# A change to a kernel

A Trainium2 kernel in raw Bass. Each change is traced through the code before it is run; then its result is given, and at the end why.

## The inputs

The reference program's inputs, by name, type and shape:

~~~text
dense_ctx: float32 [512, 16]
ids: int32 [512, 39]
tbl_0: float32 [12500, 16]
tbl_1: float32 [12500, 16]
tbl_2: float32 [1000, 16]
tbl_3: float32 [12500, 16]
tbl_4: float32 [1000, 16]
tbl_5: float32 [125000, 16]
tbl_6: float32 [12500, 16]
tbl_7: float32 [1250, 16]
tbl_8: float32 [1250, 16]
tbl_9: float32 [12500, 16]
tbl_10: float32 [1250, 16]
tbl_11: float32 [125000, 16]
tbl_12: float32 [12500, 16]
tbl_13: float32 [1000, 16]
tbl_14: float32 [1250, 16]
tbl_15: float32 [1250, 16]
tbl_16: float32 [1250, 16]
tbl_17: float32 [12500, 16]
tbl_18: float32 [12500, 16]
tbl_19: float32 [125000, 16]
tbl_20: float32 [125000, 16]
tbl_21: float32 [1000, 16]
tbl_22: float32 [12500, 16]
tbl_23: float32 [12500, 16]
tbl_24: float32 [1000, 16]
tbl_25: float32 [1000, 16]
tbl_26: float32 [1250, 16]
tbl_27: float32 [125000, 16]
tbl_28: float32 [1250, 16]
tbl_29: float32 [1000, 16]
tbl_30: float32 [1250, 16]
tbl_31: float32 [1250, 16]
tbl_32: float32 [1250, 16]
tbl_33: float32 [1250, 16]
tbl_34: float32 [1000, 16]
tbl_35: float32 [125000, 16]
tbl_36: float32 [1000, 16]
tbl_37: float32 [1000, 16]
tbl_38: float32 [125000, 16]
W_top1: float32 [208, 512]
b_top1: float32 [512]
W_top2: float32 [512, 256]
b_top2: float32 [256]
W_top3: float32 [256, 1]
L0_rec_W0: float32 [1521, 128]
L0_rec_W1: float32 [2496, 128]
~~~

## The kernel

This version passes the check below. Lines that stand in the diff are not repeated here, as marked.

~~~python
from contextlib import ExitStack
import numpy as np
import concourse.bass as bass
from concourse import mybir
ALU = mybir.AluOpType
ACT = mybir.ActivationFunctionType
AX = mybir.AxisListType
F32 = mybir.dt.float32
F32R = mybir.dt.float32r
I32 = mybir.dt.int32
U32 = mybir.dt.uint32
P = 128
B = 512
# ... lines 14 to 27 stand in the diff
FR = F + 1
QUADS = 4
T0 = 7
DUOS = [[0, 1], [2, 3], [4, 5], [6]]
ND = len(DUOS)
G = 5
T1 = G * QUADS
SPREAD = [0, 3]
WIDE = [1, 2, 4]
SPREAD_FROM = [0, 4, 32, 12]
WIDE_FROM = [[8, 16], [28, 35], [20, 24]]
WHOLE = 2
VT = (G - 1) * QUADS
VG = G - 1
# ... lines 42 to 47 stand in the diff
    return n // G * VG + n % G + (n % G < WHOLE)
def slot1(g):
    return QUADS * (VG if g == WHOLE else g - (g > WHOLE))
def rows_of(f):
    return [2 * QUADS * (f - STEP * q) + 2 * q for q in range(QUADS) if 0 <= f - STEP * q < 2 * STEP]
def pairs():
    order = [(f, f) for f in range(F)] + [(i, j) for i in range(F) for j in range(i + 1, F)]
    return [order[P * t:P * t + P] for t in range(T0)]
def build(nc, ids, base, table, select, w0a, w0b, mix, w1, wt1, bt1, wt2, bt2, wt3, dense, out):
    with ExitStack() as ctx:
        def sb(name, shape, dt=F32):
            return ctx.enter_context(nc.sbuf_tensor(name, shape, dt))
        def ps(name, shape):
# ... lines 61 to 71 stand in the diff
        w0 = sb("w0", [P, T0, P])
        mix_sb = sb("mix_sb", [P, T0, F])
        w1_sb = sb("w1_sb", [P, T1, P])
        w1_hi = sb("w1_hi", [P, VT, P], F32R)
        w1_lo = sb("w1_lo", [P, VT, P], F32R)
        squares = sb("squares", [P, RING0, 2, N])
        z = sb("z", [P, RING, QUADS, N])
        z_hi = sb("z_hi", [P, RING, QUADS, N], F32R)
        z_lo = sb("z_lo", [P, RING, QUADS, N], F32R)
        staging = z[:, :, :, :].rearrange("p r a n -> p (r a n)")
        select_in = staging[:, 0:(T0 + len(SPREAD)) * P]
        w0b_sb = staging[:, (T0 + len(SPREAD)) * P:(2 * T0 + len(SPREAD)) * P]
        h = sb("h", [P, 2, N])
        direct = sb("direct", [HALF, N])
        cur1 = sb("cur1", [P, N])
        feat_a = sb("feat_a", [P, B])
        feat_b = sb("feat_b", [HALF + DENSE, B])
        wt1a_sb = sb("wt1a_sb", [P, M1])
        wt1b_sb = sb("wt1b_sb", [HALF + DENSE, M1])
        wt2_sb = sb("wt2_sb", [P, M1 // P, M2])
        wt3_sb = sb("wt3_sb", [P, M2 // P])
        bt1_sb = sb("bt1_sb", [P, M1 // P])
        bt2_sb = sb("bt2_sb", [P, M2 // P])
        y_sb = sb("y_sb", [1, B])
        spread = ps("spread", [P, QUADS, N])
# ... lines 97 to 108 stand in the diff
        mix_in = sem("mix_in")
        w1_in = sem("w1_in")
        mlp_in = sem("mlp_in")
        rows_ready = sem("rows_ready")
        select_ready = sem("select_ready")
        w0_ready = sem("w0_ready")
        mixed = sem("mixed")
        w1_hi_ready = sem("w1_hi_ready")
        w1_lo_ready = sem("w1_lo_ready")
        gathered = [sem(f"gathered_{b}") for b in range(BUFS)]
        found_hi_done = sem("found_hi_done")
        found_lo_done = sem("found_lo_done")
        rows_out = [sem(f"rows_out_{b}") for b in range(BUFS)]
        placed = [sem(f"placed_{b}") for b in range(BUFS)]
        filler_in = sem("filler_in")
        wide_in = [sem(f"wide_in_{i}") for i in range(len(WIDE))]
        summed = sem("summed")
        squared = sem("squared")
        contracted0 = sem("contracted0")
        h_ready = sem("h_ready")
        evicted0 = sem("evicted0")
        reduced0 = sem("reduced0")
        spread_done = sem("spread_done")
        multiplied = sem("multiplied")
        hi_done = sem("hi_done")
        lo_done = sem("lo_done")
        contracted1_hi = sem("contracted1_hi")
        contracted1 = sem("contracted1")
        evicted1 = sem("evicted1")
        reduced1 = sem("reduced1")
        hid1_done = sem("hid1_done")
        hid1_relu = sem("hid1_relu")
        hid2_done = sem("hid2_done")
        hid2_relu = sem("hid2_relu")
        y_done = sem("y_done")
        y_ready = sem("y_ready")
# ... lines 145 to 175 stand in the diff
                    sp.wait_ge(multiplied, G * (c - BUFS + 1))
                lay_out(c)
                if c >= BUFS:
                    sp.wait_ge(spread_done, len(SPREAD) * (c - BUFS + 1))
# ... lines 180 to 204 stand in the diff
        @block.gpsimd
        def _(pool):
            pool.wait_ge(rows_ready, 1)
# ... lines 208 to 254 stand in the diff
                    act.wait_ge(contracted1, G * CHUNKS - 2)
                act.wait_ge(hid1_done, m + 1 + (M1 // P if batch == late else 0))
                nc.scalar.activation(hid1[m][:, batch], hid1_acc[m][:, batch], ACT.Relu,
                                     bias=bt1_sb[:, m:m + 1]).then_inc(hid1_relu, 1)
            def hid2_act(m, batch):
                act.wait_ge(hid2_done, m + 1 + (M2 // P if batch == late else 0))
                nc.scalar.activation(hid2[m][:, batch], hid2_acc[m][:, batch], ACT.Relu,
# ... lines 262 to 304 stand in the diff
            hid2_act(0, early)
            evict1(CHUNKS - 1)
            hid2_act(1, early)
            for m in range(M1 // P):
                hid1_act(m, late)
            for m in range(M2 // P):
                hid2_act(m, late)
            act.wait_ge(y_done, 2)
            nc.scalar.activation(y_sb[:, :], y_acc, ACT.Copy).then_inc(y_ready, 1)
# ... lines 314 to 371 stand in the diff
                    if n + 1 < G * CHUNKS:
                        multiply(n + 1)
                    if is_v(n):
# ... lines 375 to 399 stand in the diff
                for _ in range(count):
                    nc.tensor.matmul(acc[:, :], select_sb[:, 0, :],
# ... lines 402 to 451 stand in the diff
                cols = slice(m * P, m * P + P)
                if m == 0 and batch == early:
                    pe.wait_ge(mlp_in, 16 * 8)
                    pe.wait_ge(reduced0, CHUNKS)
                    pe.wait_ge(reduced1, CHUNKS - 1)
                    pe.wait_ge(squared, ND * CHUNKS)
# ... lines 458 to 464 stand in the diff
                                 start=True, stop=False)
                nc.tensor.matmul(hid1_acc[m][:, batch], wt1a_sb[:, cols], feat_a[:, batch],
                                 start=False, stop=True).then_inc(hid1_done, 1)
            def hid2_of(m, batch):
                if batch == late:
                    pe.wait_ge(hid2_relu, m + 1)
                for k in range(M1 // P):
                    if m == 0:
                        pe.wait_ge(hid1_relu, k + 1 + (M1 // P if batch == late else 0))
                    last = nc.tensor.matmul(hid2_acc[m][:, batch], wt2_sb[:, k, m * P:m * P + P], hid1[k][:, batch],
                                            start=(k == 0), stop=(k == M1 // P - 1))
                last.then_inc(hid2_done, 1)
            def y_of(batch):
                for k in range(M2 // P):
                    pe.wait_ge(hid2_relu, k + 1 + (M2 // P if batch == late else 0))
# ... lines 480 to 493 stand in the diff
            for d in range(ND):
# ... lines 495 to 531 stand in the diff
            pe.wait_ge(reduced1, CHUNKS)
            for m in range(M1 // P):
                hid1_of(m, late)
            y_of(early)
            for m in range(M2 // P):
                hid2_of(m, late)
            y_of(late)
# ... lines 539 to 550 stand in the diff
    mix = np.zeros((T0 * P, F), np.float32)
    for t, tile_pairs in enumerate(pairs()):
        for r, (i, j) in enumerate(tile_pairs, HALF if t == T0 - 1 else 0):
            w0a[t * P + r] = from_w0[i, j]
            if i != j:
                w0b[t * P + r] = from_w0[j, i]
            for f in (i, j):
                row = rows_of(f)[0]
                select[row:row + 2, t, r] = 1.0
                mix[t * P + r, f] = -1.0 if i != j else 2.0
    w1 = np.zeros((P, T1, P), np.float32)
    from_w1 = np.asarray(inputs["L0_rec_W1"]).reshape(F, HALF, P)
    for i, g in enumerate(SPREAD):
        for q in range(QUADS):
            for a in range(2):
                f = SPREAD_FROM[q] + 2 * i + a
                row = [r for r in rows_of(f) if r // 32 == q][0]
                select[row:row + 2, T0 + i, HALF * a:HALF * a + HALF] = 1.0
                w1[HALF * a:HALF * a + HALF, slot1(g) + q] = from_w1[f]
    spread_fields = {SPREAD_FROM[q] + k for q in range(QUADS) for k in range(2 * len(SPREAD))}
    for i, g in enumerate(WIDE):
        for a in range(2):
            for k in range(QUADS):
                f = WIDE_FROM[i][a] + k
                if f not in spread_fields:
                    w1[HALF * a:HALF * a + HALF, slot1(g) + k] = from_w1[f]
# ... lines 577 to 584 stand in the diff
        "w0b": by_tile(w0b).reshape(P, T0 * P),
        "mix": by_tile(mix),
        "w1": w1,
        "wt1": np.asarray(inputs["W_top1"]),
        "bt1": np.ascontiguousarray(np.asarray(inputs["b_top1"]).reshape(M1 // P, P).T),
        "wt2": np.ascontiguousarray(np.asarray(inputs["W_top2"]).reshape(M1 // P, P, M2).transpose(1, 0, 2)),
        "bt2": np.ascontiguousarray(np.asarray(inputs["b_top2"]).reshape(M2 // P, P).T),
        "wt3": np.ascontiguousarray(np.asarray(inputs["W_top3"]).reshape(M2 // P, P).T),
        "dense": np.ascontiguousarray(np.asarray(inputs["dense_ctx"]).T),
    }
def kernel(**inputs):
    import concourse.bacc as bacc
    from concourse.bass_utils import run_bass_kernel_spmd
    nc = bacc.Bacc("TRN2", target_bir_lowering=False, num_devices=1)
    arrays, args = {}, []
    for name, a in layout(inputs).items():
        arrays[f"in_{name}_dram"] = a
        args.append(nc.dram_tensor(f"in_{name}_dram", a.shape, mybir.dt.from_np(a.dtype), kind="ExternalInput").ap())
    args.append(nc.dram_tensor("out_0_dram", (1, B), F32, kind="ExternalOutput").ap())
    build(nc, *args)
    got = run_bass_kernel_spmd(nc, [arrays], core_ids=[0]).results[0]["out_0_dram"]
    return got.reshape(B, 1)
~~~

## The check

Each version is built for the chip and then run in the instruction-level simulator with its race detector on. The run must end, and the outputs must be finite and agree with the reference within bounds. A version can fail by a data race, a semaphore race, a deadlock, NaN or inf, wrong values, a read of memory that it has not written, or a refusal by the build. The simulator fills memory that was never written with NaN and refuses most reads of bytes that still belong to an earlier tile.

## Change 1, to the kernel above

~~~diff
--- before.py
+++ after.py
@@ -14,14 +14,15 @@
 F = 39
 D = 16
 HALF = 64
-CB = 32
-N = CB * D
-CHUNKS = B // CB
-SETS = 3
-GP = SETS * F
-SLOTS = -(-CB // SETS)
-GW = SLOTS * D
-SET_COLS = [GW, GW, N - 2 * GW]
+SIZES = [16, 16] + [32] * 15
+CHUNKS = len(SIZES)
+START = [sum(SIZES[:c]) for c in range(CHUNKS)]
+WIDTH = [size * D for size in SIZES]
+N = max(WIDTH)
+GP = 125
+SLOTS = [-(-F * size // GP) for size in SIZES]
+SLOT0 = [sum(SLOTS[:c]) for c in range(CHUNKS)]
+GW = max(SLOTS) * D
 DENSE = 16
 M1, M2 = 512, 256
 STEP = 8
@@ -42,6 +43,7 @@
 RING = 3
 RING0 = 2
 BUFS = 3
+LATE = range(1, 7)
 def is_v(n):
     return n % G != WHOLE
 def v_count(n):
@@ -61,11 +63,11 @@
             return ctx.enter_context(nc.psum_tensor(name, shape, F32))
         def sem(name):
             return ctx.enter_context(nc.semaphore(name))
-        ids_sb = sb("ids_sb", [GP, CHUNKS * SLOTS], I32)
-        base_sb = sb("base_sb", [GP, 1])
-        rows_sb = sb("rows_sb", [GP, CHUNKS * SLOTS], U32)
+        ids_sb = sb("ids_sb", [GP, sum(SLOTS)], I32)
+        base_sb = sb("base_sb", [GP, sum(SLOTS)], I32)
+        rows_sb = sb("rows_sb", [GP, sum(SLOTS)], U32)
         found = sb("found", [GP, BUFS, 3, GW])
-        x_rows = nc.dram_tensor("x_rows", (BUFS, 3, FR, N), F32, kind="Internal")
+        x_rows = nc.dram_tensor("x_rows", (BUFS, 3, FR * N), F32, kind="Internal")
         x_wide = sb("x_wide", [P, len(WIDE), QUADS * N])
         x_parts = sb("x_parts", [P, BUFS, N], F32R)
         select_sb = sb("select_sb", [P, T0 + len(SPREAD), P], F32R)
@@ -97,12 +99,12 @@
         sums = ps("sums", [P, 2, N])
         acc0 = ps("acc0", [P, N])
         acc1 = ps("acc1", [P, N])
-        hid1 = [z[:, 2, m, :] for m in range(M1 // P)]
-        hid2 = [z[:, 0, m, :] for m in range(M2 // P)]
+        hid1 = [z[:, 1, m, :] for m in range(M1 // P)]
+        hid2 = [z[:, 2, m, :] for m in range(M2 // P)]
         hid1_acc = [sums[:, 0, :], sums[:, 1, :], acc0[:, :], spread[:, 0, :]]
         hid2_acc = [spread[:, 1 + m, :] for m in range(M2 // P)]
         y_acc = spread[0:1, 3, :]
-        early, late = slice(0, B - CB), slice(B - CB, B)
+        early, late = slice(0, START[-1]), slice(START[-1], B)
         ids_in = sem("ids_in")
         select_in_done = sem("select_in_done")
         w0_in = sem("w0_in")
@@ -145,31 +147,33 @@
         out_done = sem("out_done")
         def uses(c):
             return c // BUFS + 1
+        def gathers(c):
+            return sum(SLOTS[c % BUFS:c + 1:BUFS])
         block = ctx.enter_context(nc.Block())
         @block.sync
         def _(sp):
             def lay_out(c):
-                b = c % BUFS
+                b, w = c % BUFS, SLOTS[c] * D
                 sp.wait_ge(found_lo_done, c + 1)
-                for s, w in enumerate(SET_COLS):
-                    start = x_rows[b, 0, 0, GW * s:GW * s + 1]
-                    sp.dma_start(bass.AP(start.tensor, start.offset, [[N, F], [FR * N, 3], [1, w]]),
-                                 found[F * s:F * s + F, b, :, 0:w]).then_inc(rows_out[b], 16)
+                start = x_rows[b, 0, 0:1]
+                sp.dma_start(bass.AP(start.tensor, start.offset, [[w, GP], [FR * N, 3], [1, w]]),
+                             found[:, b, :, 0:w]).then_inc(rows_out[b], 16)
             def place(c):
-                b = c % BUFS
-                sp.wait_ge(rows_out[b], 16 * SETS * uses(c))
+                b, w = c % BUFS, WIDTH[c]
+                sp.wait_ge(rows_out[b], 16 * uses(c))
                 for half in range(2):
-                    start = x_rows[b, half, 0, 0:1]
-                    sp.dma_start(x_parts[half:P:2, b, :].bitcast(F32),
-                                 bass.AP(start.tensor, start.offset, [[N, 2 * STEP], [STEP * N, QUADS], [1, N]])
+                    start = x_rows[b, half, 0:1]
+                    sp.dma_start(x_parts[half:P:2, b, 0:w].bitcast(F32),
+                                 bass.AP(start.tensor, start.offset, [[w, 2 * STEP], [STEP * w, QUADS], [1, w]])
                                  ).then_inc(placed[b], 16)
             def widen(c, i):
+                w = WIDTH[c]
                 if c:
                     sp.wait_ge(multiplied, G * (c - 1) + WIDE[i] + 1)
                 for a, f in enumerate(WIDE_FROM[i]):
-                    sp.dma_start(x_wide[HALF * a:HALF * a + HALF, i, :],
-                                 x_rows[c % BUFS, 2, f:f + QUADS, :].rearrange("f n -> (f n)").unsqueeze(0)
-                                 .to_broadcast([HALF, QUADS * N])).then_inc(wide_in[i], 16)
+                    sp.dma_start(x_wide[HALF * a:HALF * a + HALF, i, 0:QUADS * w],
+                                 x_rows[c % BUFS, 2, f * w:(f + QUADS) * w].unsqueeze(0)
+                                 .to_broadcast([HALF, QUADS * w])).then_inc(wide_in[i], 16)
             def bring(c):
                 if c >= BUFS:
                     sp.wait_ge(placed[c % BUFS], 32 * uses(c - BUFS))
@@ -180,25 +184,28 @@
                     sp.wait_ge(summed, ND * (c - BUFS + 1))
                 place(c)
             sp.dma_start(ids_sb[:, :], ids).then_inc(ids_in, 16)
-            sp.dma_start(w1_sb[:, :, :], w1).then_inc(w1_in, 16)
-            for dst, src in ((wt1a_sb[:, :], wt1[HALF:HALF + P, :]),
-                             (wt1b_sb[0:HALF, :], wt1[0:HALF, :]),
-                             (wt1b_sb[HALF:, :], wt1[HALF + P:, :]),
-                             (wt2_sb[:, :, :], wt2), (wt3_sb[:, :], wt3), (bt1_sb[:, :], bt1),
-                             (bt2_sb[:, :], bt2), (feat_b[HALF:, :], dense)):
-                sp.dma_start(dst, src).then_inc(mlp_in, 16)
-            sp.wait_ge(filler_in, 16)
+            sp.dma_start(w0[:, :, :], w0a).then_inc(w0_in, 16)
+            sp.dma_start(mix_sb[:, :, :], mix).then_inc(mix_in, 16)
+            sp.wait_ge(filler_in, 32)
             bring(0)
-            widen(0, 0)
-            widen(0, 1)
+            for i in range(len(WIDE)):
+                widen(0, i)
             bring(1)
-            widen(0, 2)
-            bring(2)
             for c in range(CHUNKS - 1):
-                for i in range(len(WIDE)):
-                    widen(c + 1, i)
-                if c + BUFS < CHUNKS:
-                    bring(c + BUFS)
+                widen(c + 1, 0)
+                widen(c + 1, 1)
+                if c + 2 < CHUNKS and c + 1 not in LATE:
+                    bring(c + 2)
+                widen(c + 1, 2)
+                if c + 2 < CHUNKS and c + 1 in LATE:
+                    bring(c + 2)
+                if c == 2:
+                    for dst, src in ((wt1a_sb[:, :], wt1[HALF:HALF + P, :]),
+                                     (wt1b_sb[0:HALF, :], wt1[0:HALF, :]),
+                                     (wt1b_sb[HALF:, :], wt1[HALF + P:, :]),
+                                     (wt2_sb[:, :, :], wt2), (wt3_sb[:, :], wt3), (bt1_sb[:, :], bt1),
+                                     (bt2_sb[:, :], bt2), (feat_b[HALF:, :], dense)):
+                        sp.dma_start(dst, src).then_inc(mlp_in, 16)
             sp.wait_ge(y_ready, 1)
             sp.dma_start(out, y_sb[:, :]).then_inc(out_done, 16)
             sp.wait_ge(out_done, 16)
@@ -208,47 +215,52 @@
             for c in range(CHUNKS):
                 b = c % BUFS
                 if c >= BUFS:
-                    pool.wait_ge(rows_out[b], 16 * SETS * uses(c - BUFS))
-                for s in range(SLOTS):
+                    pool.wait_ge(rows_out[b], 16 * uses(c - BUFS))
+                for s in range(SLOTS[c]):
+                    i = SLOT0[c] + s
                     pool.indirect_dma_start(
                         out=found[:, b, 2, s * D:s * D + D], out_offset=None, in_=table,
-                        in_offset=bass.IndirectOffsetOnAxis(ap=rows_sb[:, c * SLOTS + s:c * SLOTS + s + 1], axis=0)
+                        in_offset=bass.IndirectOffsetOnAxis(ap=rows_sb[:, i:i + 1], axis=0)
                     ).then_inc(gathered[b], 16)
         @block.scalar
         def _(act):
             def split(c):
-                b = c % BUFS
-                act.wait_ge(gathered[b], 16 * SLOTS * uses(c))
-                nc.scalar.activation(found[:, b, 0, :].bitcast(F32R), found[:, b, 2, :],
+                b, w = c % BUFS, SLOTS[c] * D
+                act.wait_ge(gathered[b], 16 * gathers(c))
+                nc.scalar.activation(found[:, b, 0, 0:w].bitcast(F32R), found[:, b, 2, 0:w],
                                      ACT.Copy).then_inc(found_hi_done, 1)
             def square(q):
-                n = len(DUOS[q % ND])
+                w, n = WIDTH[q // ND], len(DUOS[q % ND])
                 rows = slice(0, P) if n == 2 else slice(HALF, P)
                 act.wait_ge(summed, q + 1)
                 if q >= RING0:
                     act.wait_ge(contracted0, q - RING0 + 1)
-                nc.scalar.activation(squares[rows, q % RING0, 0:n, :], sums[rows, 0:n, :], ACT.Square).then_inc(squared, 1)
+                nc.scalar.activation(squares[rows, q % RING0, 0:n, 0:w], sums[rows, 0:n, 0:w],
+                                     ACT.Square).then_inc(squared, 1)
             def evict0(c):
-                par = c % 2
+                par, w = c % 2, WIDTH[c]
                 act.wait_ge(contracted0, ND * (c + 1))
                 if c >= 2:
                     act.wait_ge(multiplied, G * (c - 1))
-                nc.scalar.activation(h[0:HALF, par, :], acc0[0:HALF, :], ACT.Relu, scale=0.5).then_inc(h_ready, 1)
-                nc.scalar.activation(h[HALF:P, par, :], acc0[0:HALF, :], ACT.Relu, scale=0.5).then_inc(h_ready, 1)
+                nc.scalar.activation(h[0:HALF, par, 0:w], acc0[0:HALF, 0:w], ACT.Relu, scale=0.5).then_inc(h_ready, 1)
+                nc.scalar.activation(h[HALF:P, par, 0:w], acc0[0:HALF, 0:w], ACT.Relu, scale=0.5).then_inc(h_ready, 1)
                 if c:
                     act.wait_ge(reduced0, c)
-                nc.scalar.activation(direct[:, :], acc0[HALF:P, :], ACT.Relu, scale=0.5).then_inc(evicted0, 1)
+                nc.scalar.activation(direct[:, 0:w], acc0[HALF:P, 0:w], ACT.Relu, scale=0.5).then_inc(evicted0, 1)
             def evict1(c):
+                w = WIDTH[c]
                 act.wait_ge(contracted1, G * (c + 1))
                 if c:
                     act.wait_ge(reduced1, c)
-                nc.scalar.activation(cur1[:, :], acc1[:, :], ACT.Relu).then_inc(evicted1, 1)
+                nc.scalar.activation(cur1[:, 0:w], acc1[:, 0:w], ACT.Relu).then_inc(evicted1, 1)
             def high_part(n):
                 act.wait_ge(multiplied, n + 1)
                 if n >= RING and is_v(n - RING):
                     act.wait_ge(lo_done, v_count(n - RING))
                     act.wait_ge(contracted1_hi, v_count(n - RING))
-                nc.scalar.activation(z_hi[:, n % RING], z[:, n % RING], ACT.Copy).then_inc(hi_done, 1)
+                w = WIDTH[n // G]
+                nc.scalar.activation(z_hi[:, n % RING, :, 0:w], z[:, n % RING, :, 0:w],
+                                     ACT.Copy).then_inc(hi_done, 1)
             def hid1_act(m, batch):
                 if m == 0 and batch == early:
                     act.wait_ge(mlp_in, 16 * 8)
@@ -262,43 +274,54 @@
                                      bias=bt2_sb[:, m:m + 1]).then_inc(hid2_relu, 1)
             act.dma_start(base_sb[:, :], base).then_inc(ids_in, 16)
             act.dma_start(select_in, select).then_inc(select_in_done, 16)
-            filler = x_rows[0, 0, F, 0:1]
-            act.dma_start(bass.AP(filler.tensor, filler.offset, [[3 * FR * N, BUFS], [FR * N, 2], [1, N]]),
-                          select[0:2 * BUFS, 0:N].rearrange("(b h) n -> b h n", h=2)).then_inc(filler_in, 16)
-            act.dma_start(w0[:, :, :], w0a).then_inc(w0_in, 16)
+            filler = x_rows[0, 0, 0:1]
+            for w, count in ((N, BUFS), (WIDTH[0], 2)):
+                act.dma_start(bass.AP(filler.tensor, filler.offset + F * w, [[3 * FR * N, count], [FR * N, 2], [1, w]]),
+                              select[0:2 * count, 0:w].rearrange("(b h) n -> b h n", h=2)).then_inc(filler_in, 16)
             act.dma_start(w0b_sb, w0b).then_inc(w0_in, 16)
-            act.dma_start(mix_sb[:, :, :], mix).then_inc(mix_in, 16)
+            act.dma_start(w1_sb[:, :, :], w1).then_inc(w1_in, 16)
             act.wait_ge(select_in_done, 16)
             nc.scalar.activation(select_sb[:, :, :].rearrange("p t m -> p (t m)"), select_in,
                                  ACT.Copy).then_inc(select_ready, 1)
+            split(0)
             act.wait_ge(w1_in, 16)
             nc.scalar.activation(w1_hi[:, :, :], w1_sb[:, 0:VT, :], ACT.Copy).then_inc(w1_hi_ready, 1)
-            split(0)
             for d in range(ND):
                 square(d)
+            split(1)
             evict0(0)
-            split(1)
             high_part(0)
-            high_part(1)
-            square(ND)
-            square(ND + 1)
             for c in range(CHUNKS):
+                nxt = ND * (c + 1)
                 for g in range(G):
                     n = G * c + g
                     if g == 0 and c:
                         evict1(c - 1)
-                    if g < 2 and c + 1 < CHUNKS:
-                        square(ND * (c + 1) + 2 + g)
-                    if g > 2 and c + 2 < CHUNKS:
-                        square(ND * (c + 2) + g - 3)
-                    if 0 < n < G * CHUNKS - 1 and is_v(n + 1):
+                    if c == 1:
+                        if g == 0:
+                            split(2)
+                        if g == 3:
+                            square(nxt)
+                        if g == 4:
+                            square(nxt + 1)
+                    elif c + 1 in LATE:
+                        if g < ND:
+                            square(nxt + g)
+                    elif c + 1 < CHUNKS and 1 + g < ND:
+                        square(nxt + 1 + g)
+                    if g == G - 1 and c + 2 < CHUNKS and c + 2 not in LATE:
+                        square(nxt + ND)
+                    if n == 2 * G - 1:
+                        square(nxt + 2)
+                        square(nxt + 3)
+                        evict0(2)
+                        split(3)
+                    if n + 1 < G * CHUNKS and is_v(n + 1):
                         high_part(n + 1)
-                    if g == 2 and c + 1 < CHUNKS:
+                    if c != 1 and g == (3 if c + 1 in LATE else 2) and c + 1 < CHUNKS:
                         evict0(c + 1)
-                    if n == 1:
-                        split(2)
-                    if g == G - 1 and c + BUFS < CHUNKS:
-                        split(c + BUFS)
+                    if c > 1 and c + 2 < CHUNKS and g == (G - 1 if c + 1 in LATE else 2):
+                        split(c + 2)
                     if c == CHUNKS - 1 and g > 2:
                         for m in [[0, 1], [2, 3]][g - 3]:
                             hid1_act(m, early)
@@ -314,58 +337,59 @@
         @block.vector
         def _(dve):
             def split(c):
-                b = c % BUFS
+                b, w = c % BUFS, SLOTS[c] * D
                 dve.wait_ge(found_hi_done, c + 1)
-                nc.vector.tensor_tensor(found[:, b, 1, :].bitcast(F32R), found[:, b, 2, :], found[:, b, 0, :],
+                nc.vector.tensor_tensor(found[:, b, 1, 0:w].bitcast(F32R), found[:, b, 2, 0:w], found[:, b, 0, 0:w],
                                         ALU.subtract).then_inc(found_lo_done, 1)
             def multiply(n):
                 c, g = n // G, n % G
+                w = WIDTH[c]
                 if g == 0:
                     dve.wait_ge(h_ready, 2 * (c + 1))
                 if g in SPREAD:
                     dve.wait_ge(spread_done, len(SPREAD) * c + SPREAD.index(g) + 1)
-                    x = spread[:, :, :]
+                    x = spread[:, :, 0:w]
                 else:
                     dve.wait_ge(wide_in[WIDE.index(g)], 32 * (c + 1))
-                    x = x_wide[:, WIDE.index(g), :].rearrange("p (t n) -> p t n", n=N)
+                    x = x_wide[:, WIDE.index(g), 0:QUADS * w].rearrange("p (t n) -> p t n", n=w)
                 if n >= RING and is_v(n - RING):
                     dve.wait_ge(lo_done, v_count(n - RING))
                 elif n >= RING:
                     dve.wait_ge(contracted1, n - RING + 1)
-                nc.vector.tensor_tensor(z[:, n % RING], x,
-                                        h[:, c % 2, :].unsqueeze(1).to_broadcast([P, QUADS, N]),
+                nc.vector.tensor_tensor(z[:, n % RING, :, 0:w], x,
+                                        h[:, c % 2, 0:w].unsqueeze(1).to_broadcast([P, QUADS, w]),
                                         ALU.mult).then_inc(multiplied, 1)
             def low_part(n):
                 dve.wait_ge(hi_done, v_count(n))
                 if n >= RING and is_v(n - RING):
                     dve.wait_ge(contracted1, n - RING + 1)
-                nc.vector.tensor_tensor(z_lo[:, n % RING], z[:, n % RING], z_hi[:, n % RING],
+                w = WIDTH[n // G]
+                nc.vector.tensor_tensor(z_lo[:, n % RING, :, 0:w], z[:, n % RING, :, 0:w], z_hi[:, n % RING, :, 0:w],
                                         ALU.subtract).then_inc(lo_done, 1)
             def reduce0(c):
                 dve.wait_ge(evicted0, c + 1)
-                nc.vector.tensor_reduce(feat_b[0:HALF, c * CB:c * CB + CB],
-                                        direct[:, :].rearrange("p (b d) -> p b d", d=D), AX.X,
+                nc.vector.tensor_reduce(feat_b[0:HALF, START[c]:START[c] + SIZES[c]],
+                                        direct[:, 0:WIDTH[c]].rearrange("p (b d) -> p b d", d=D), AX.X,
                                         ALU.add).then_inc(reduced0, 1)
             def reduce1(c):
                 dve.wait_ge(evicted1, c + 1)
-                nc.vector.tensor_reduce(feat_a[:, c * CB:c * CB + CB],
-                                        cur1[:, :].rearrange("p (b d) -> p b d", d=D), AX.X,
+                nc.vector.tensor_reduce(feat_a[:, START[c]:START[c] + SIZES[c]],
+                                        cur1[:, 0:WIDTH[c]].rearrange("p (b d) -> p b d", d=D), AX.X,
                                         ALU.add).then_inc(reduced1, 1)
             dve.wait_ge(ids_in, 32)
-            nc.vector.tensor_scalar(rows_sb[:, :], ids_sb[:, :], base_sb[:, 0:1], None,
-                                    ALU.add).then_inc(rows_ready, 1)
+            nc.vector.tensor_tensor(rows_sb[:, :], ids_sb[:, :], base_sb[:, :], ALU.add).then_inc(rows_ready, 1)
+            split(0)
             dve.wait_ge(w0_in, 32)
             nc.vector.tensor_tensor(w0[:, :, :], w0[:, :, :], w0b_sb.rearrange("p (t m) -> p t m", m=P),
                                     ALU.add).then_inc(w0_ready, 1)
             dve.wait_ge(mixed, 1)
             nc.vector.tensor_copy(w0[0:F, 0, :], acc1[0:F, 0:P]).then_inc(w0_ready, 1)
-            split(0)
             dve.wait_ge(w1_hi_ready, 1)
             nc.vector.tensor_tensor(w1_lo[:, :, :], w1_sb[:, 0:VT, :], w1_hi[:, :, :],
                                     ALU.subtract).then_inc(w1_lo_ready, 1)
+            split(1)
             dve.wait_ge(select_ready, 1)
             multiply(0)
-            split(1)
             for c in range(CHUNKS):
                 for g in range(G):
                     n = G * c + g
@@ -375,25 +399,28 @@
                         low_part(n)
                     if n == 0:
                         reduce0(0)
-                    if n == 1:
+                    if n == G:
                         split(2)
+                    if n == 2 * G - 1:
+                        split(3)
                     if g == 1 and c:
                         reduce1(c - 1)
                     if g == G - 1 and c + 1 < CHUNKS:
                         reduce0(c + 1)
-                    if g == G - 1 and c + BUFS < CHUNKS:
-                        split(c + BUFS)
+                    if c > 1 and c + 2 < CHUNKS and g == (G - 1 if c + 1 in LATE else 2):
+                        split(c + 2)
             reduce1(CHUNKS - 1)
         @block.tensor
         def _(pe):
             def add_up(q):
                 c = q // ND
+                w = WIDTH[c]
                 if q % ND == 0:
                     pe.wait_ge(placed[c % BUFS], 32 * uses(c))
                 if q:
                     pe.wait_ge(squared, q)
                 for a, t in enumerate(DUOS[q % ND]):
-                    last = nc.tensor.matmul(sums[:, a, :], select_sb[:, t, :], x_parts[:, c % BUFS, :],
+                    last = nc.tensor.matmul(sums[:, a, 0:w], select_sb[:, t, :], x_parts[:, c % BUFS, 0:w],
                                             start=True, stop=True)
                 last.then_inc(summed, 1)
             def keep_busy(acc, count):
@@ -402,50 +429,53 @@
                                      select_sb[:, 0:N // P, :].rearrange("p t m -> p (t m)"), start=True, stop=True)
             def contract0(q):
                 c, d = q // ND, q % ND
+                w = WIDTH[c]
                 if d == 0 and c:
                     pe.wait_ge(evicted0, c)
                 pe.wait_ge(squared, q + 1)
                 rows = slice(0, P) if d < ND - 1 else slice(HALF, P)
                 for a, t in enumerate(DUOS[d]):
-                    last = nc.tensor.matmul(acc0[:, :], w0[rows, t, :], squares[rows, q % RING0, a, :],
+                    last = nc.tensor.matmul(acc0[:, 0:w], w0[rows, t, :], squares[rows, q % RING0, a, 0:w],
                                             start=(t == 0), stop=(t == T0 - 1))
                 last.then_inc(contracted0, 1)
             def spread_out(n):
                 c, i = n // G, SPREAD.index(n % G)
+                w = WIDTH[c]
                 if i:
                     pe.wait_ge(multiplied, G * c + SPREAD[i - 1] + 1)
                 elif c:
                     pe.wait_ge(multiplied, G * (c - 1) + SPREAD[-1] + 1)
                 for q in range(QUADS):
                     rows = slice(32 * q, 32 * q + 32)
-                    last = nc.tensor.matmul(spread[:, q, :], select_sb[rows, T0 + i, :], x_parts[rows, c % BUFS, :],
+                    last = nc.tensor.matmul(spread[:, q, 0:w], select_sb[rows, T0 + i, :], x_parts[rows, c % BUFS, 0:w],
                                             start=True, stop=True)
                 last.then_inc(spread_done, 1)
             def contract1_hi(n):
                 c, g, r = n // G, n % G, n % RING
+                w = WIDTH[c]
                 if g == 0 and c:
                     pe.wait_ge(evicted1, c)
                 pe.wait_ge(hi_done, v_count(n))
                 for a in range(QUADS):
                     t = slot1(g) + a
-                    nc.tensor.matmul(acc1[:, :], w1_hi[:, t, :], z_hi[:, r, a, :], start=(t == 0), stop=False)
-                    last = nc.tensor.matmul(acc1[:, :], w1_lo[:, t, :], z_hi[:, r, a, :], start=False, stop=False)
+                    nc.tensor.matmul(acc1[:, 0:w], w1_hi[:, t, :], z_hi[:, r, a, 0:w], start=(t == 0), stop=False)
+                    last = nc.tensor.matmul(acc1[:, 0:w], w1_lo[:, t, :], z_hi[:, r, a, 0:w], start=False, stop=False)
                 last.then_inc(contracted1_hi, 1)
             def contract1_lo(n):
-                g, r = n % G, n % RING
+                g, r, w = n % G, n % RING, WIDTH[n // G]
                 pe.wait_ge(lo_done, v_count(n))
                 for a in range(QUADS):
-                    last = nc.tensor.matmul(acc1[:, :], w1_hi[:, slot1(g) + a, :], z_lo[:, r, a, :],
+                    last = nc.tensor.matmul(acc1[:, 0:w], w1_hi[:, slot1(g) + a, :], z_lo[:, r, a, 0:w],
                                             start=False, stop=(g == G - 1 and a == QUADS - 1))
                 last.then_inc(contracted1, 1)
             def contract1_whole(n, beside):
-                r = n % RING
+                r, w = n % RING, WIDTH[n // G]
                 pe.wait_ge(multiplied, n + 1)
-                nc.tensor.matmul(acc1[:, :], w1_sb[0:HALF, VT, :], z[0:HALF, r, 0, :], start=False, stop=False)
+                nc.tensor.matmul(acc1[:, 0:w], w1_sb[0:HALF, VT, :], z[0:HALF, r, 0, 0:w], start=False, stop=False)
                 if beside is not None:
                     contract0(beside)
                 for a in range(1, QUADS):
-                    last = nc.tensor.matmul(acc1[:, :], w1_sb[:, VT + a, :], z[:, r, a, :],
+                    last = nc.tensor.matmul(acc1[:, 0:w], w1_sb[:, VT + a, :], z[:, r, a, 0:w],
                                             start=False, stop=False)
                 last.then_inc(contracted1, 1)
             def hid1_of(m, batch):
@@ -458,7 +488,7 @@
                 if m == 2 and batch == early:
                     pe.wait_ge(evicted0, CHUNKS)
                 if m == 3 and batch == early:
-                    pe.wait_ge(multiplied, G * CHUNKS)
+                    pe.wait_ge(multiplied, G * (CHUNKS - 1) + SPREAD[-1] + 1)
                 if batch == late:
                     pe.wait_ge(hid1_relu, m + 1)
                 nc.tensor.matmul(hid1_acc[m][:, batch], wt1b_sb[:, cols], feat_b[:, batch],
@@ -480,14 +510,15 @@
                     last = nc.tensor.matmul(y_acc[:, batch], wt3_sb[:, k:k + 1], hid2[k][:, batch],
                                             start=(k == 0), stop=(k == M2 // P - 1))
                 last.then_inc(y_done, 1)
+            pe.wait_ge(select_ready, 1)
+            keep_busy(acc0, 14)
             pe.wait_ge(w0_ready, 1)
             pe.wait_ge(mix_in, 16)
             for t in range(T0):
                 last = nc.tensor.matmul(acc1[0:F, 0:P], mix_sb[:, t, :], w0[:, t, :],
                                         start=(t == 0), stop=(t == T0 - 1))
             last.then_inc(mixed, 1)
-            pe.wait_ge(select_ready, 1)
-            keep_busy(acc0, 30)
+            keep_busy(acc0, 5)
             add_up(0)
             spread_out(0)
             pe.wait_ge(w0_ready, 2)
@@ -495,37 +526,54 @@
                 if d + 1 < ND:
                     add_up(d + 1)
                 contract0(d)
-            keep_busy(acc1, 14)
+            keep_busy(acc1, 12)
             pe.wait_ge(w1_in, 16)
             pe.wait_ge(w1_lo_ready, 1)
             for c in range(CHUNKS):
+                nxt = ND * (c + 1)
                 for g in range(G):
                     n = G * c + g
-                    if n == 0:
-                        contract1_hi(0)
-                        add_up(ND)
-                        add_up(ND + 1)
-                        contract0(ND)
-                    elif g == 0:
+                    if g == 0 and c:
                         contract1_lo(n - 1)
                     if (n + 2) % G in SPREAD and n + 2 < G * CHUNKS:
                         spread_out(n + 2)
-                    if g < 2 and c + 1 < CHUNKS:
-                        add_up(ND * (c + 1) + 2 + g)
-                        contract0(ND * (c + 1) + 1 + g)
-                    if g > 2 and c + 2 < CHUNKS:
-                        add_up(ND * (c + 2) + g - 3)
-                    if g == G - 1 and c + 2 < CHUNKS:
-                        contract0(ND * (c + 2))
-                    if c == CHUNKS - 1 and g >= 2:
-                        for m in [[0], [1], [2, 3]][g - 2]:
+                    if c == 1:
+                        if g == 4:
+                            add_up(nxt + 1)
+                            contract0(nxt)
+                    elif c + 1 in LATE:
+                        if 0 < g < ND:
+                            add_up(nxt + g)
+                            contract0(nxt + g - 1)
+                    elif c + 1 < CHUNKS and 1 + g < ND:
+                        add_up(nxt + 1 + g)
+                        contract0(nxt + g)
+                    if c == CHUNKS - 1 and g > 2:
+                        for m in [[0, 1], [2, 3]][g - 3]:
                             hid1_of(m, early)
                     if g and is_v(n - 1):
                         contract1_lo(n - 1)
-                    if n and is_v(n):
+                    if is_v(n):
                         contract1_hi(n)
-                    elif n:
-                        contract1_whole(n, ND * (c + 1) + ND - 1 if c + 1 < CHUNKS else None)
+                    elif c + 1 < CHUNKS and c + 1 not in LATE:
+                        contract1_whole(n, nxt + ND - 1)
+                    else:
+                        contract1_whole(n, None)
+                    if c == 1:
+                        if g == 3:
+                            add_up(nxt)
+                        if g == 4:
+                            for d in range(1, ND):
+                                if d + 1 < ND:
+                                    add_up(nxt + d + 1)
+                                contract0(nxt + d)
+                    elif c + 1 in LATE:
+                        if g == 0:
+                            add_up(nxt)
+                        if g == ND - 1:
+                            contract0(nxt + ND - 1)
+                    if g == G - 1 and c + 2 < CHUNKS and c + 2 not in LATE:
+                        add_up(nxt + ND)
             hid2_of(0, early)
             contract1_lo(G * CHUNKS - 1)
             hid2_of(1, early)
@@ -539,12 +587,15 @@
 def layout(inputs):
     ids = np.ascontiguousarray(inputs["ids"]).astype(np.int32)
     tables = [np.ascontiguousarray(inputs[f"tbl_{f}"]) for f in range(F)]
-    by_set = np.zeros((SETS, F, CHUNKS, SLOTS), np.int32)
-    for s, cols in enumerate(SET_COLS):
-        w = cols // D
-        rows = ids.reshape(CHUNKS, CB, F)[:, s * SLOTS:s * SLOTS + w]
-        by_set[s, :, :, 0:w] = rows.transpose(2, 0, 1)
-    starts = np.cumsum([0] + [t.shape[0] for t in tables])[:F].astype(np.float32)
+    starts = np.cumsum([0] + [t.shape[0] for t in tables])[:F].astype(np.int32)
+    by_slot, base = np.zeros((2, GP, sum(SLOTS)), np.int32)
+    for c, size in enumerate(SIZES):
+        cols = slice(SLOT0[c], SLOT0[c] + SLOTS[c])
+        flat, flat_base = np.zeros((2, GP * SLOTS[c]), np.int32)
+        flat[0:F * size] = ids[START[c]:START[c] + size].T.reshape(-1)
+        flat_base[0:F * size] = np.repeat(starts, size)
+        by_slot[:, cols] = flat.reshape(GP, SLOTS[c])
+        base[:, cols] = flat_base.reshape(GP, SLOTS[c])
     from_w0 = np.asarray(inputs["L0_rec_W0"]).reshape(F, F, P)
     w0a, w0b = np.zeros((2, T0 * P, P), np.float32)
     select = np.zeros((P, T0 + len(SPREAD), P), np.float32)
@@ -577,8 +628,8 @@
     def by_tile(a):
         return np.ascontiguousarray(a.reshape(T0, P, -1).transpose(1, 0, 2))
     return {
-        "ids": by_set.reshape(GP, CHUNKS * SLOTS),
-        "base": np.tile(starts, SETS).reshape(GP, 1),
+        "ids": by_slot,
+        "base": base,
         "table": np.concatenate(tables),
         "select": select.reshape(P, (T0 + len(SPREAD)) * P),
         "w0a": by_tile(w0a),
~~~

### Trace

1. The diff, hunk by hunk.
   - Constants: `SIZES = [16, 16] + [32] * 15`, so `CHUNKS` = 17, `GP` = 125, `SLOTS` = 5, 5, 10…, `GW` = 160, and `LATE = range(1, 7)`.
   - Buffers: `ids_sb`, `base_sb` and `rows_sb` become [125, 160]; `x_rows` is flat per part; `hid1` and `hid2` move to z slots 1 and 2.
   - SP: `lay_out` is one DMA, `place` and `widen` take width w, bringing is reordered, and the MLP loads move.
   - Pool: gather counts follow `SLOTS[c]`.
   - ACT: widths, two filler DMAs, new positions for `split`, `square` and `evict0`.
   - DVE: widths, an integer add for rows, new `split` positions.
   - PE: widths, and new positions for `add_up` and `contract0`; chunk 2 gets its own `c == 1` branch.
   - Host: ids and bases packed by slot.

2. Does the packing agree on both sides? Flat index f·size + b goes to partition flat // SLOTS, slot flat % SLOTS. `lay_out` writes partition p at p·w with w = SLOTS·16, so element (f, b, d) lands at f·WIDTH + b·16 + d, which is what `place` and `widen` read. Size 32: 125·160 = 20000 elements against 39·512 = 19968 of data and 20480 of room. Size 16: 10000 against 9984. The surplus slots gather table row 0, which is finite.

3. Is row 39 of `x_rows`, which `place` reads (16 + 24 = 40 rows), always written? Filler goes to 19968..20480 in three buffers and to 9984..10240 in buffers 0 and 1, where the two small chunks live. The ranges are disjoint, and `sp.wait_ge(filler_in, 32)` precedes `bring(0)`, so the few elements `lay_out` rewrites are ordered. `widen` reads at most row 38 (35 + 4).

4. Gather counts: `gathers(3)` = SLOTS[0] + SLOTS[3] = 15, so ACT waits for 240 on `gathered[0]`. Pool reuses `found` only after `rows_out[b]` reaches 16·uses(c−3), a full DMA completion. This closes.

5. Row arithmetic: I32 + I32 into U32 on DVE runs in fp32, exact below 2^24; the earlier form had the same fp32 sum. Operands are SBUF at the same partitions, hence legal. Space: found shrinks 6336 to 5760 bytes, ids and rows 704 to 640 each, base grows 4 to 640; the net is negative.

6. Tail slots. Last n is 84. `hid1` is slot 1, last used by n = 82 (a whole step), guarded by `contracted1 >= G * CHUNKS - 2` = 83. `hid2` is slot 2, n = 83; `contract1_lo(83)` precedes `hid2_of(0, early)` on PE, and it waits on `lo_done`. Bank `spread[:, 0]` for `hid1_acc[3]` waits for multiplied 84, the multiply of n = 83, the last reader of `spread`. These hold.

7. Deadlock around the special chunk. SP's `bring(2)` needs `found_lo_done` 3, from DVE `split(2)` at n = 5, after `multiply(6)`; that needs `widen(1, 0)`, issued earlier. At n = 9 DVE's `multiply(10)` needs `h_ready` 6, from ACT's `evict0(2)`, which needs `contracted0` 12 from PE's end of n = 9. PE gets there needing `low_part(8)` and `high_part(9)`, both earlier. No cycle.

8. Who guards `x_parts` for its two readers? `add_up` waits `placed[c % BUFS]` at 32·uses(c) when q % ND == 0. `spread_out` waits only on `multiplied`, then reads `x_parts[rows, c % BUFS, 0:w]`. So every `spread_out` of a chunk must follow that chunk's first `add_up` in PE order.

9. Run that order. Prologue: `add_up(0)` then `spread_out(0)`. Chunk 1: `add_up(4)` at the end of n = 0, `spread_out(5)` at n = 3. Good. Chunk 3 (c = 2): `add_up(12)` at the end of n = 10, `spread_out(15)` at n = 13. Good. Chunk 7: `add_up(28)` at the end of c = 5, n = 29, `spread_out(35)` at n = 33. Good.

10. Chunk 2 (c = 1, nxt = 8): at n = 8, g = 3, the top test `(n + 2) % G in SPREAD` gives 0, so `spread_out(10)` is issued. The branch `if c == 1: if g == 3: add_up(nxt)` stands at the bottom of the same trip, after `contract1_hi(8)`. So PE reads `x_parts[:, 2]` before it waits `placed[2] >= 32`.

11. Does another wait carry that order? `spread_out(10)` waits multiplied ≥ 5·1 + 3 + 1 = 9, that is `multiply(8)`. That multiply depends on `spread_done` 4, `h_ready` 4 and `lo_done` for n = 5, all chunk 1. `multiply(7)` and the earlier ones depend on `widen(1, i)`, all issued before `bring(2)`. `placed[2]` is otherwise awaited only in SP's `bring(5)`. PE's earlier waits concern chunks 0 and 1 as well. ACT and DVE never wait on `placed`.

12. Could SP's progress imply it? `place(2)` follows `split(2)` at n = 5, a DRAM write wait, then two DMAs. The `widen(2, i)` loads come afterwards, but multiplies of chunk 2 start only at `multiply(10)`, which itself needs `spread_out(10)`. The Trainium skill's DMA page says data has landed only once the full semaphore count has arrived, so nothing orders the two `place(2)` writes before the matmul reads.

13. Other reuse: `place(c)` for c ≥ 3 waits `spread_done` and `summed` of chunk c − 3, so later overwrites are ordered. `widen(c, i)` waits for the multiply that last read its part.

14. Weighing: the rest closes. The unordered pair is `place(2)` writing buffer 2 and `spread_out(10)` reading it. It is the first use of that buffer, so if the DMA were late the read would also meet unwritten bytes; but the missing order exists on every schedule, whatever the timing. A data race is the forecast.

Verdict before the run: it fails with a data race (chance of passing: 6 in 100).

### Result

The version failed with a data race.

~~~text
RaceCondition: Single-core race (core 0)
READ(x_parts) without proper synchronization with prior op WRITE(x_parts) that updates placed_2 to 16, but this READ only waited on placed_2 >= 0. The prior op is SDMA packets on HWDGE queue of SP (qSPDynamicHW) engines 0,1,2,3,4,5,6,7,8,9,10,11,12,13,14,15 (#22 on engine 0).
Prior Instruction I-84 :  SP DMACopy wait:S[rows_out_2]>=16 out=[dt.float32@x_parts_set+1024:[[3072, 64], [1, 1], [1, 512]]] in=[dt.float32@x_rows_set+122880:[[512, 16], [4096, 4], [1, 512]]] queue=qSPDynamicHW mode=Copy oob_is_err=True cce_op=AluOpType.bypass single_packet=False ant_dge_precooked=False  update:S[placed_2]+=16
Current Instruction I-2291 :  PE Matmult wait:S[multiplied]>=9 out=[dt.float32@spread_set:[[2048, 128], [1, 512]]] in=[dt.float32r@x_parts_set+1024:[[1536, 32], [1, 512]], dt.float32r@select_sb_set+896:[[1152, 32], [1, 128]]] start_tensor_calc=True stop_tensor_calc=True tile_size=(32, 128) tile_position=(0, 0) 
~~~

## Trying a fix

Steps 8 and 10 found it: matmul I-2291, on `multiplied` >= 9, is `spread_out(10)`; DMA I-84 is the first half of `place(2)`, bringing `placed_2` to 16. Its counted wait comes later, in `add_up(8)`. The repair gives each chunk's first `spread_out` that wait.

~~~diff
--- before.py
+++ after.py
@@ -442,4 +442,6 @@
                 c, i = n // G, SPREAD.index(n % G)
                 w = WIDTH[c]
+                if i == 0:
+                    pe.wait_ge(placed[c % BUFS], 32 * uses(c))
                 if i:
                     pe.wait_ge(multiplied, G * c + SPREAD[i - 1] + 1)
~~~

`spread_out(10)` now waits for `placed[2]` at 32, both halves landed. The new risk is a deadlock: `bring(2)` needs `split(2)` at n = 5 and `multiply(4)`, and both need only PE work before n = 8, so the wait can be met. The next increments of that semaphore, from `place(5)`, wait on chunk 2's `summed` and `spread_done`, hence come after this wait. For other chunks it repeats a wait already passed. A second, hidden fault remains possible. Chance of passing: 88 in 100.

The patched version deadlocked.

~~~text
DeadlockException: Deadlock detected!
simulate(): machine quiescent with 6 timeline(s) still parked — deadlock:
  Core 0: SP waits for DVE, DVE waits for ACT, ACT waits for PE, PE waits for SP.
  Core 0: SP is stuck at I-178 (DMACopy, kernel.py:159): found_lo_done (Sem116) is 7 and must be >= 8. DVE I-1728 (TensorTensor, kernel.py:342) would add 1, but DVE is stuck at it; 9 more instructions would add to it.
  Core 0: DVE is stuck at I-1728 (TensorTensor, kernel.py:342): found_hi_done (Sem115) is 7 and must be >= 8. ACT I-1104 (Activation, kernel.py:230) would add 1, but comes 3 instructions after I-1099, where ACT is stuck; 9 more instructions would add to it.
[cut]
~~~

### A second try, on top of the first

The race on `x_parts` is no longer reported; another fault from the change shows. SP's I-178, wanting `found_lo_done` 8, is `lay_out(7)`; DVE's I-1728, wanting `found_hi_done` 8, is `split(7)`. ACT's I-1104 is its own `split(7)`, and nine more follow for chunks 8 to 16. The message is cut before ACT and PE. By the code, ACT at n = 29 runs `square(28)` before `split(7)`. `square(28)` needs `add_up(28)`, which waits for `placed[1]` from `place(7)`, behind `lay_out(7)`. Only c = 5 has this order: for c >= 6 `split(c + 2)` comes at g = 2, and for c = 2 to 4 that `square` is skipped. The repair moves ACT's split ahead of the square in the trip, since it waits only on gathers.

~~~diff
--- before.py
+++ after.py
@@ -310,4 +310,6 @@
                     elif c + 1 < CHUNKS and 1 + g < ND:
                         square(nxt + 1 + g)
+                    if c > 1 and c + 2 < CHUNKS and g == (G - 1 if c + 1 in LATE else 2):
+                        split(c + 2)
                     if g == G - 1 and c + 2 < CHUNKS and c + 2 not in LATE:
                         square(nxt + ND)
@@ -321,6 +323,4 @@
                     if c != 1 and g == (3 if c + 1 in LATE else 2) and c + 1 < CHUNKS:
                         evict0(c + 1)
-                    if c > 1 and c + 2 < CHUNKS and g == (G - 1 if c + 1 in LATE else 2):
-                        split(c + 2)
                     if c == CHUNKS - 1 and g > 2:
                         for m in [[0, 1], [2, 3]][g - 3]:
~~~

ACT's `split(7)` now precedes `square(28)`. DVE reaches its own split after `multiply(30)`, `low_part(29)` and `reduce0(6)`, whose inputs come from ACT and PE work up to n = 28, so `place(7)` can finish and release `add_up(28)`. In other trips the split also precedes `high_part` and `evict0`, but its gathers need only older chunks' rows laid out. Counts and space are unchanged. The tail was not reached, so a hidden fault there is the main risk. Chance of passing: 85 in 100.

The patched version passed the check.

The passing run confirms both repairs together: PE's wait on `placed` before a chunk's first `spread_out`, and ACT's split ahead of `square(28)`. No run tested the moved split without that wait, and the patched version was not run on a chip. The patch cures both faults and keeps the change. It gives up some freedom: a late gather now also holds back `high_part(n + 1)`, and `evict0(c + 1)` for c >= 6.

## Why change 1 failed

Before the change `add_up(ND * (c + 2) + g - 3)` issued `add_up(8)` at n = 3, well before `spread_out(10)` at n = 8, so the wait in `add_up` covered both readers.

The deciding rule is the Trainium skill's page on DMA: data has landed only at the full semaphore count.

The second fault has its own rule: an engine must not queue an instruction that needs a chunk's data ahead of its own share in producing that data. The original kernel kept this by a wide margin. ACT ran `split(c + BUFS)` at g = 4 of trip c, three chunks ahead, while `square(ND * (c + 2) + g - 3)` reached only two chunks ahead. At c = 5 the change has both two chunks ahead in one trip, with the square first.

On a chip. A chip has no other order here, so its matmul could read bytes not yet placed; whether timing hides that is not run.

The trace in hindsight. Step 10 decided it, and step 11 then showed that no other wait carries the order.

One slip in step 11: "otherwise awaited only in SP's `bring(5)`". `bring(8)`, `bring(11)` and `bring(14)` await `placed[2]` as well. They come later, so the argument stands.

The first result does not test step 7's deadlock claim; the patched version, which keeps the `c == 1` branch, ran to its end.

Step 14's "the rest closes" is false, because the deadlock search of step 7 stopped at the special chunk. The run of the first try deadlocked at chunk 7, where `LATE` ends; the first run had stopped at the race before it got there. The same search had to be made at each point where a condition on `LATE` switches, with the order inside one trip of ACT read line by line.

To carry over. When a reader has no wait of its own on a DMA semaphore and relies on an earlier instruction of the same engine to wait, recheck the issue order for every chunk after a rescheduling, above all the one with a special branch. Search for deadlocks at every chunk where a schedule condition switches, too: an engine must produce its share of a chunk before it waits for anything made from that share.
